# A change to a kernel

A Trainium2 kernel in raw Bass. Each change is traced through the code before it is run; then its result is given, and at the end why.

## The inputs

From the reference program:

~~~python
kernel_name = 'mk_gps_d1_gnn_r8_06b73c'
~~~

The reference program's inputs, by name, type and shape:

~~~text
x: float32 [12500, 256]
src: int32 [200000]
dst: int32 [200000]
L0_gnn_W: float32 [256, 256]
L0_gnn_att_src: float32 [4, 64]
L0_gnn_att_dst: float32 [4, 64]
L0_gnn_bias: float32 [256]
L0_mix_w_qkv: float32 [256, 768]
L0_mix_b_qkv: float32 [768]
L0_mix_kln_g: float32 [32]
L0_mix_kln_b: float32 [32]
L0_mix_vln_g: float32 [32]
L0_mix_vln_b: float32 [32]
L0_mix_w1: float32 [256, 256]
L0_mix_b1: float32 [256]
L0_mix_w2: float32 [256, 256]
L0_mix_b2: float32 [256]
L0_ffn_attention_mask: float32 [8, 1, 1, 512]
L0_ffn_wr: float32 [256, 1]
L0_ffn_br: float32 [1]
L0_ffn_w1: float32 [256, 1024]
L0_ffn_b1: float32 [1024]
L0_ffn_w2: float32 [1024, 256]
L0_ffn_b2: float32 [256]
~~~

## The kernel

This version passes the check below. Parts that the changes do not touch are left out, as marked.

~~~python
import numpy as np
import concourse.bass as bass
from concourse import mybir
from contextlib import ExitStack
FP32 = mybir.dt.float32
BF16 = mybir.dt.bfloat16
I32 = mybir.dt.int32
I16 = mybir.dt.int16
ALU = mybir.AluOpType
ACT = mybir.ActivationFunctionType
AX = mybir.AxisListType.X
P = 128
# ... lines 13 to 19 left out
def ds(start, size):
    return bass.ds(start, size)
class Chain:
    def __init__(self, eng, sem, base=0):
        self.eng, self.sem, self.base, self.n = eng, sem, base, 0
# ... lines 25 to 28 left out
def gps_kernel(nc, n_nodes, n_edges, x, src, dst, Wg, att_src, att_dst, g_bias, w_qkv, b_qkv, kln_g, kln_b,
# ... lines 30 to 34 left out
    NPAD = x.shape[0]
    NB = NPAD // P
    NP = NB // 2
# ... lines 38 to 41 left out
    K_SEL = max(1, int(0.5 * n_nodes)) - 1
    NQ = -(-K_SEL // (2 * P))
# ... lines 44 to 59 left out
    GB = 7
# ... lines 61 to 65 left out
    DUMMY = float(NPAD)
    assert NB == 2 * NP and NP % 2 == 1 and NQ % 2 == 1 and n_edges <= EP and NB % GB == 0 and NB > FLAT[-2]
    assert NT <= P * SJ and NT % SJ == 0 and NIX <= 1024 and FIXED < NPRX and NP == 2 * FIXED + 1 and NB < P - 1
    assert KVC % 2 == 0 and W % IT == 0 and 0 < NKA < NK0 and NK0 % 2 == 1
    ctx = ExitStack()
    with ctx:
        def sb(name, shape, dt=FP32):
            return ctx.enter_context(nc.sbuf_tensor(name, shape, dt))
        def sem(name):
            return ctx.enter_context(nc.semaphore(name))
        tab_d = nc.dram_tensor("tab_d", [NPAD + 1, TR], FP32).ap()
        xnT_d = nc.dram_tensor("xnT_d", [NP, P, 2 * 2 * P], FP32).ap()
        pair_d = nc.dram_tensor("pair_d", [EP + P, 2], I32).ap()
        rows_d = nc.dram_tensor("rows_d", [NPAD, RW], FP32).ap()
        accP_d = nc.dram_tensor("accP_d", [(NB + 2) * P, ROW], FP32).ap()
# ... lines 81 to 87 stand in the diff
        iota_f = sb("iota_f", [P, P])
        pcol = sb("pcol", [P, 1])
        ident = sb("ident", [P, P])
        ones = sb("ones", [P, P])
        stat = sb("stat", [P, NB, 2])
        wnode = sb("wnode", [P, NB])
        kvw = sb("kvw", [P, 2, 2 * D])
        bkv = sb("bkv", [P, 2 * D])
        valid_last = sb("valid_last", [P, 1])
        block_base = sb("block_base", [P, NB])
        pos_i = sb("pos_i", [P, NB], I32)
        nodeP = sb("nodeP", [P, NB + 1, 2 * HG + 2])
        sidxF = sb("sidxF", [P, NSX], I16)
        penI = sb("penI", [P, NIX], BF16)
        itab = sb("itab", [1, NIX + NB + 4 * NPRX + 10], I32)
        FB0, ST0, MI0 = NIX, NIX + NB, NIX + NB + 4 * NPRX + 2
        G = sb("G", [P, 2, CT, ROW])
        sidx = sb("sidx", [P, 2, CT], I32)
# ... lines 106 to 116 left out
        def piece(n, p=P):
            a = work[0:p, o[0]:o[0] + n]
            o[0] += n
            return a
        U1, U2, U4, U3 = CT * HG, IC * HG, HG, IC * HG
        U = piece(U1 + U2 + U4 + U3)
        We = bank[6][:, 0:U1 + U2 + U4]
        Wa = piece(4 * ACT_G * HG)
        GW = HG * (IC + 1)
        penF = piece(GW + 1)
        L0, fw, bw = piece(GW), piece(GW), piece(GW)
        mI = piece(IC * HG)
        sng = piece(1)
        assert o[0] <= WORK
        o[0] = 0
        hm, hs = piece(HG), piece(HG)
        hU = piece(HT * HG + 2 * HG)
        hW = piece(HT * HG + HG)
        hoff = piece(1)
        hval, hidxF = piece(HT), piece(HT)
        hsum = piece(ROW)
        tix, hidx = piece(1).bitcast(I32), piece(HT).bitcast(I32)
        hwin = piece(2 * HT).bitcast(I32)
# ... lines 140 to 143 left out
        def gpiece(n):
            a = Gf[:, go[0]:go[0] + n]
            go[0] += n
            return a
# ... lines 148 to 177 left out
            sem("vhv"), sem("vho"), sem("tix_ready"), sem("hwin_in"), sem("hidx_ready"), sem("hrow_in"), sem("hu_ready"),
            sem("hw_ready"), sem("heavy_done"))
        pace = sem("pace")
        mw_in, mw_pe, mw_dve = sem("mw_in"), sem("mw_pe"), sem("mw_dve")
        xtm_in, xm_ld, mix_out = ([sem(f"{n}{s}") for s in (0, 1)] for n in ("xtm_in", "xm_ld", "mix_out"))
        m_up, m_act, m_down, mix_ready, t3_ready = (sem("m_up"), sem("m_act"), sem("m_down"), sem("mix_ready"), sem("t3_ready"))
        n_in = [sem("n_in0"), sem("n_in1")]
        h_mm, h_act, o_mm, e_out, rec_ready, u_scaled, t_ready, sc_ready, x_scaled, x_read = (
            sem("h_mm"), sem("h_act"), sem("o_mm"), sem("e_out"), sem("rec_ready"), sem("u_scaled"), sem("t_ready"),
            sem("sc_ready"), sem("x_scaled"), sem("x_read"))
        x_ready = sem("x_ready")
        v_var, v_std = sem("v_var"), sem("v_std")
        z_ready, b_ready, vna, vnp, vnw, zs_ready = (
            sem("z_ready"), sem("b_ready"), sem("vna"), sem("vnp"), sem("vnw"), sem("zs_ready"))
# ... lines 192 to 199 stand in the diff
            sem("f_up"), sem("f_act"), sem("f_down"), sem("f_y"), [sem("f_out0"), sem("f_out1")], sem("vff"))
        block = ctx.enter_context(nc.Block())
        def settled(eng, semaphore, value):
            eng.wait_ge(semaphore, value)
            eng.sem_inc(pace, 1)
        def barrier(eng, n):
            eng.drain().then_inc(bar, 1)
            eng.wait_ge(bar, 5 * n)
        go[0] = 0
        rowN = gpiece(NB * RW).rearrange("p (b w) -> p b w", w=RW)
        wcat = gpiece(2 * ROW).rearrange("p (c n) -> p c n", c=2)
        attb = gpiece(2 * D).rearrange("p (a n) -> p a n", a=2)
        wtmp = gpiece(2 * D).rearrange("p (a n) -> p a n", a=2)
        wraw = gpiece(2 * 3 * D).rearrange("p (c n) -> p c n", c=2)
        braw = gpiece(3 * D)
        wmean = gpiece(48)
        gbB = gpiece(ROW)
        cntw = gpiece(2 * GB * P).bitcast(I32).rearrange("p (a b e) -> p a b e", a=2, b=GB)
        win = gpiece(3 * GB * W * 2).bitcast(I32).rearrange("p (a b w k) -> p a b w k", a=3, b=GB, k=2)
        hit = gpiece(GB * P)
        pr_s, pr_d = gpiece(NT).bitcast(I32), gpiece(NT).bitcast(I32)
        assert go[0] <= 2 * CT * ROW
        ao = [0]
        def apiece(n):
            a = accf[:, ao[0]:ao[0] + n]
# ... lines 225 to 232 left out
        iotaI = apiece(NIX).bitcast(I32)
        pcolI = apiece(1).bitcast(I32)
        iota_w = apiece(NIX)
        samp = apiece(SJ).bitcast(I32)
        hiI, loI = apiece(SJ).bitcast(I32), apiece(SJ).bitcast(I32)
# ... lines 238 to 240 left out
        idxT = apiece(NB).bitcast(I32)
        tileF, cntF = apiece(NB + 1), apiece(NB + 1)
        base128, nval, nmatch, rsF, deg, key = (apiece(NB) for _ in range(6))
        rs_i = apiece(NB).bitcast(I32)
# ... lines 245 to 254 left out
        nbI = apiece(2).bitcast(I32)
# ... lines 256 to 262 left out
        pr = oneh[:, 0:2 * NT].bitcast(I32).rearrange("p (t k) -> p t k", k=2)
        pr_end = apiece(2).bitcast(I32)
# ... lines 265 to 267 left out
        tab_v = tab_d[0:NPAD].rearrange("(q t p) n -> q p t n", t=2, p=P)
# ... lines 269 to 275 left out
        R2 = (NP - 1) // 2
# ... lines 277 to 293 left out
        def mpiece(n):
            a = accf[:, mo[0]:mo[0] + n]
# ... lines 296 to 315 left out
        def two_slots():
            return gpiece(2 * 2 * D).rearrange("p (s t n) -> p s t n", s=2, t=2)
        xpl, xm_in, t1, t2, uu, x2, zz, bb = (two_slots() for _ in range(8))
        junk = gpiece(D)
        var2 = gpiece(4)
        bst2 = gpiece(12)
        mv2 = gpiece(8).rearrange("p (s t k) -> p s t k", s=2, t=2)
        dsum = gpiece(2 * HG).rearrange("p (t h) -> p t h", t=2)
        rec, wrc = (gpiece(4 * HG).rearrange("p (s t h) -> p s t h", s=2, t=2) for _ in range(2))
        assert go[0] <= 2 * CT * ROW
        def load_mix(sp):
# ... lines 327 to 339 left out
            for k, a in ((0, vln_g), (1, vln_b)):
                sp.dma_start(vrow[:, k, :], a[None, :].to_broadcast([P, CM])).then_inc(mw_in, 16)
            sp.dma_start(b2row[0:1, :], m_b2[None, :]).then_inc(mw_in, 16)
            sp.dma_start(wrr, f_wr.rearrange("d o -> o d").to_broadcast([P, D])).then_inc(mw_in, 16)
            sp.dma_start(brc, f_br[None, :].to_broadcast([P, 1])).then_inc(mw_in, 16)
        MW = 16 * (4 + 2 * (1 + P // CM) + 2 * (P // CM) + 2 + 3)
        def mix_weights_dve(dve, lk):
# ... lines 347 to 357 left out
            gain = vrow[:, None, 0, :].to_broadcast([P, P // CM, CM])
            bias = vrow[:, None, 1, :].to_broadcast([P, P // CM, CM])
            def hv(a):
                return a.rearrange("p (h n) -> p h n", n=CM)
            for c in (0, 1):
# ... lines 363 to 371 left out
                for h in range(P // CM):
                    r = slice(h * CM, (h + 1) * CM)
# ... lines 374 to 417 left out
        def node_load(sp, q, s):
            sp.dma_start(xm_in[:, s, :, :], mix_v[ds(q, 1)].rearrange("a p t n -> p (a t) n")).then_inc(n_in[s], 16)
            sp.dma_start(xpl[:, s, :, :], tab_v[ds(q, 1)].rearrange("a p t n -> p (a t) n")[:, :, 0:D]).then_inc(n_in[s], 16)
        def node_loads(sp):
            def store(q, s):
                settled(sp, b_ready, q + 3)
                for view, rows in ((z_v, zz), (base_v, bb), (out_v, bb)):
                    sp.dma_start(view[ds(q, 1)].rearrange("a p t n -> p (a t) n"), rows[:, s, :, :]).then_inc(b_out[s], 16)
# ... lines 426 to 430 left out
            with sp.Fori(0, R2 - 1) as r:
# ... lines 432 to 436 left out
            for s in (0, 1):
                sp.wait_ge(b_out[s], 48 * (R2 + 2 - s))
        def node_steps(eng, step):
            step(0, 0, 0, True)
            step(1, 1, 0, True)
            with eng.Fori(1, R2 - 1) as r:
                step(2 * r, 0, r, True)
                step(2 * r + 1, 1, r, True)
            step(NP - 3, 0, R2 - 1, True)
            step(NP - 2, 1, R2 - 1, True)
            step(NP - 1, 0, R2, False)
        def heads(a):
            return a.rearrange("p t (h n) -> p t h n", h=HG)
        def wide(a):
            return a[:, :, :, None].to_broadcast([P, 2, HG, CG])
        def node_dve(dve):
            v = nc.vector
            KNA, KNB, KNW = 5, 5, 2
            def weights_of(q, s, r):
                ck = Chain(dve, vna, KNA * q)
                dve.wait_ge(own_in[s], 32 * r + 32)
                aq = acc[:, ds(2 * q, 2), D:ROW]
# ... lines 459 to 470 left out
            def node_weight(q, s):
                wk = Chain(dve, vnw, KNW * q)
                dve.wait_ge(z_ready, q + 1)
                for t in (0, 1):
                    wk(v.scalar_tensor_tensor(junk, zz[:, s, t, :], 1.0, wrr, ALU.mult, ALU.mult, accum_out=wnode[:, ds(2 * q + t, 1)]))
# ... lines 476 to 505 left out
        def node_pool(pool):
# ... lines 507 to 509 left out
            def own_sums(q):
                for b in (2 * q, 2 * q + 1):
                    g.indirect_dma_start(out=acc[:, b, :], out_offset=None, in_=accP_d[0:NPAD],
                                         in_offset=bass.IndirectOffsetOnAxis(ap=pos_i[:, b:b + 1], axis=0)).then_inc(own_in[q % 2], 16)
            def scale_sums(q, s):
                pool.wait_ge(rec_ready, q + 1)
                pool.wait_ge(own_in[s], 32 * (q // 2) + 32)
                g.tensor_tensor(heads(uu[:, s]), heads(acc[:, ds(2 * q, 2), 0:D]), wide(rec[:, s]), ALU.mult).then_inc(u_scaled, 1)
            def step(q, s, r, more):
# ... lines 519 to 523 left out
                pool.wait_ge(b_out[s], 48 * r + 48)
# ... lines 525 to 531 left out
        def node_act(act):
            a = nc.scalar
            act.sem_inc(b_out[0], 48)
            act.sem_inc(b_out[1], 48)
# ... lines 536 to 538 left out
            def step(q, s, r, more):
# ... lines 540 to 544 left out
                act.wait_ge(b_out[s], 48 * r + 48)
                for t in (0, 1):
                    last = a.activation(zz[:, s, t, :], x2[:, s, t, :], ACT.Identity, bias=mv2[:, s, t, 0:1], scale=mv2[:, s, t, 1:2])
                last.then_inc(z_ready, 1)
            exponent(0, 0)
            node_steps(act, step)
        o[0] = 0
        wp, cmpb, rank, sel, eqm = (gpiece(NB) for _ in range(5))
        wcnt = piece(8)
        cnt3, bits3, keep3 = piece(3), piece(3), piece(3)
        bits3_i, cand3 = piece(3).bitcast(I32), piece(3).bitcast(I32)
        cmp3 = gpiece(3 * NB).rearrange("p (k b) -> p k b", k=3)
        lower = gpiece(P)
        assert go[0] <= 2 * CT * ROW
        bits = piece(4)
# ... lines 560 to 567 stand in the diff
            cur, cand, bi = bits_i[:, 0:1], bits_i[:, 1:2], bits_i[:, 2:3]
            thr = bits[:, 2:3]
            lastcol = slice(NB - 1, NB)
            lk(v.tensor_scalar(wnode[:, :], wnode[:, :], brc, None, ALU.add))
            lk(v.tensor_scalar(pen_l, valid_last[:, :], -1.0, 3.0 * BIG, ALU.add, ALU.mult))
            lk(v.tensor_scalar(wnode[:, lastcol], wnode[:, lastcol], valid_last[:, :], pen_l, ALU.mult, ALU.add))
            lk(v.tensor_scalar(lower, iota_f[:, 0:P], pcol[:, :], None, ALU.is_gt))
            lk(v.tensor_scalar(cmpb, wnode[:, :], 0.0, None, ALU.is_ge))
            lk(v.tensor_reduce(cnt, cmpb, AX, ALU.add))
            v.sem_inc(cnt_ready, 1)
            dve.wait_ge(cnt_sum, 1)
            lk(v.tensor_scalar(c0, bank[3][:, 0:1], float(K_SEL), None, ALU.is_ge))
            lk(v.tensor_scalar(sg, c0, 2.0, -1.0, ALU.mult, ALU.add))
            lk(v.tensor_scalar(kp, c0, float(2 * K_SEL - n_nodes - 1), float(n_nodes - K_SEL + 1), ALU.mult, ALU.add))
            lk(v.tensor_scalar(wp, wnode[:, :], sg, None, ALU.mult))
# ... lines 583 to 587 left out
            with dve.Fori(0, 15) as j:
                ck = Chain(dve, vth, KTH * j)
                ck(v.tensor_copy(bits3_i, bits3))
                ck(v.tensor_tensor(cand3, bits3_i, cur.to_broadcast([P, 3]), ALU.bitwise_or))
                ck(v.tensor_tensor(cmp3, wp[:, None, :].to_broadcast([P, 3, NB]), cand3.bitcast(FP32)[:, :, None].to_broadcast([P, 3, NB]), ALU.is_ge))
                ck(v.tensor_reduce(cnt3, cmp3, AX, ALU.add))
                v.sem_inc(cnt_ready, 1)
# ... lines 595 to 605 left out
            v.sem_inc(cnt_ready, 1)
# ... lines 607 to 610 left out
            lk(v.tensor_scalar(sel, wnode[:, :], thr, None, ALU.is_gt))
            lk(v.tensor_scalar(eqm, wnode[:, :], thr, None, ALU.is_equal))
            lk(v.tensor_reduce(cnt, sel, AX, ALU.add))
            v.sem_inc(cnt_ready, 1)
            dve.wait_ge(cnt_sum, 18)
            lk(v.tensor_scalar(need, bank[3][:, 0:1], -1.0, float(K_SEL), ALU.mult, ALU.add))
            tot = bank[4][:, 0:NB]
            lk(v.tensor_copy(cmpb, tot))
            lk(v.memset(wp, 0.0))
            lk(v.tensor_tensor_scan(rank, cmpb, wp, 0.0, ALU.add, ALU.add))
            lk(v.tensor_tensor(rank, rank, cmpb, ALU.subtract))
            lk(v.tensor_tensor(rank, rank, bank[5][:, 0:NB], ALU.add))
            lk(v.tensor_scalar(rank, rank, need, None, ALU.is_lt))
            lk(v.tensor_tensor(eqm, eqm, rank, ALU.mult))
# ... lines 625 to 631 stand in the diff
            lk(v.tensor_tensor(before, before, cmpb, ALU.subtract))
            lk(v.tensor_tensor(before, before, bank[5][:, 0:NB], ALU.add))
            lk(v.tensor_tensor(cmpb, node_id, before, ALU.subtract))
            lk(v.tensor_scalar(cmpb, cmpb, float(K_SEL), None, ALU.add))
            lk(v.tensor_tensor(before, before, cmpb, ALU.subtract))
# ... lines 637 to 644 stand in the diff
            te.matmul(bank[3][:, 0:1], ones[:, :], wcnt[:, 0:1], start=True, stop=True).then_inc(cnt_sum, 1)
            with pe.Fori(0, 15) as j:
                pe.wait_ge(cnt_ready, j + 2)
                te.matmul(bank[3][:, 0:3], ones[:, :], cnt3, start=True, stop=True).then_inc(cnt_sum, 1)
            pe.wait_ge(cnt_ready, 17)
            te.matmul(bank[3][:, 0:1], ones[:, :], wcnt[:, 0:1], start=True, stop=True).then_inc(cnt_sum, 1)
            pe.wait_ge(cnt_ready, 18)
            te.matmul(bank[4][:, 0:NB], ones[:, :], eqm, start=True, stop=True)
            te.matmul(bank[5][:, 0:NB], lower, eqm, start=True, stop=True)
            te.matmul(bank[3][:, 0:1], ones[:, :], wcnt[:, 0:1], start=True, stop=True).then_inc(cnt_sum, 1)
            pe.wait_ge(cnt_ready, 19)
            te.matmul(bank[4][:, 0:NB], ones[:, :], sel, start=True, stop=True)
            te.matmul(bank[5][:, 0:NB], lower, sel, start=True, stop=True).then_inc(cnt_sum, 1)
        go[0] = 0
        w1f = gpiece(2 * FH).rearrange("p (k n) -> p k n", k=2)
        w2f = gpiece(FC * D).rearrange("p (k n) -> p k n", k=FC)
        b1f = gpiece(FC)
        b2f = gpiece(D)
        hf = gpiece(2 * FC * D).rearrange("p (s f n) -> p s f n", s=2, f=FC)
# ... lines 664 to 692 stand in the diff
            pool.wait_ge(z_turned, 1)
            gather(zl, z_d, 2, z_in)
            for q in range(NQ):
                if q + 3 < NQ:
                    pool.wait_ge(z_turned, q + 2)
                    gather(zl, z_d, q + 3, z_in)
                pool.wait_ge(f_y, q + 1)
                if q:
                    pool.wait_ge(f_out[1 - q % 2], 32 * ((q + 1) // 2))
                    pool.sem_inc(y_stored, 1)
                for t in (0, 1):
                    g.indirect_dma_start(out=out, out_offset=rows_at(q, t), in_=yo[:, q % 2, t, :], in_offset=None).then_inc(f_out[q % 2], 16)
                if q + 2 < NQ:
                    gather(bl, base_d, q + 2, b_in)
            for s in (0, 1):
                pool.wait_ge(f_out[s], 32 * (RF + 1 - s))
        def ffn_pe(pe):
            te = nc.tensor
            pe.wait_ge(f_in, 64)
            def turn(q, s, u):
                pe.wait_ge(z_in[s], 32 * u + 32)
                if not isinstance(q, int) or q:
                    pe.wait_ge(zt_ready, q)
# ... lines 716 to 718 left out
                last.then_inc(z_turned, 1)
            def up(q, s, first=False):
                pe.wait_ge(zt_ready, q + 1)
# ... lines 722 to 749 left out
            up(NQ - 1, 0)
            down(NQ - 2, 1)
            pe.wait_ge(f_y, NQ - 2)
            down(NQ - 1, 0)
        def ffn_act(act):
            a = nc.scalar
            act.wait_ge(f_in, 64)
# ... lines 757 to 770 left out
            body(NQ - 1, 0, False)
        def ffn_dve(dve, lk):
            v = nc.vector
            dve.wait_ge(f_in, 64)
            KFF = 3
            def keep_z(q, s):
                dve.wait_ge(z_turned, q + 1)
                if not isinstance(q, int) or q >= 2:
                    dve.wait_ge(f_up, 4 * q - 4)
                v.tensor_copy(zt[:, s], bank[7][:, :].rearrange("p (k n) -> p k n", k=2)).then_inc(zt_ready, 1)
            def body(q, s, r, more=True):
                if more:
                    keep_z(q + 2, s)
                ck = Chain(dve, vff, KFF * q)
                dve.wait_ge(f_down, q + 1)
                ck(v.tensor_tensor(ty, bank[5 + s][:, :].rearrange("p (t n) -> p t n", t=2),
                                   b2f[:, None, :].to_broadcast([P, 2, D]), ALU.add))
# ... lines 788 to 794 stand in the diff
            keep_z(1, 1)
            body(0, 0, 0)
            with dve.Fori(1, RF) as r:
                body(2 * r - 1, 1, r - 1)
                body(2 * r, 0, r)
            body(NQ - 2, 1, RF - 1, False)
            body(NQ - 1, 0, RF, False)
        def load_blocks(eng, kind, first, n):
            eng.sem_inc(pace, 1)
            _, regs = nc.values_load_multi_w_load_instructions(itab[0:1, ds(first, n)], engines=[kind], min_val=0, max_val=NB)
            return regs
        def load_limits(eng):
            eng.sem_inc(pace, 1)
            pairs = eng.value_load(itab[0:1, MI0:MI0 + 1], min_val=FIXED + 1, max_val=NPRX)
# ... lines 809 to 816 left out
        def _(sp):
            sp.wait_ge(smp_memset, 1)
            sp.dma_start(samp[0:NT // SJ, :], dst[0:EP].rearrange("(p j e) -> p j e", j=SJ, e=P)[:, :, 0],
                         allow_slow_non_contiguous=True).then_inc(ld_s, 16)
            sp.dma_start(wcat[:, :, 0:D], Wg.rearrange("(c p) n -> p c n", p=P)).then_inc(ld_w, 16)
            sp.dma_start(attb[:, 0, :], att_src.rearrange("h c -> (h c)")[None, :].to_broadcast([P, D])).then_inc(ld_w, 16)
            sp.dma_start(attb[:, 1, :], att_dst.rearrange("h c -> (h c)")[None, :].to_broadcast([P, D])).then_inc(ld_w, 16)
            sp.dma_start(gbB[:, 0:D], g_bias[None, :].to_broadcast([P, D])).then_inc(ld_w, 16)
# ... lines 825 to 831 left out
            sp.dma_start(braw, b_qkv[None, :].to_broadcast([P, 3 * D])).then_inc(ld_kv, 16)
# ... lines 833 to 835 left out
            sp.dma_start(tab_d[NPAD:NPAD + 1], drow[0:1, :]).then_inc(dummy_out, 16)
# ... lines 837 to 862 left out
            def load_xt(q):
                sp.dma_start(xtk, xnT_d[ds(q, 1)].rearrange("a p (k n) -> p (a k) n", k=2)).then_inc(xtk_in, 16)
# ... lines 865 to 870 left out
            for g, (lo, hi) in enumerate(zip(FLAT, FLAT[1:])):
# ... lines 872 to 882 left out
            def store_block(b):
                n = nc.snap(stored, engines=[mybir.EngineType.SP], min_val=1, max_val=4 * NB)
                sp.dma_start(accP_v[ds(b, 1)].rearrange("a p r -> p (a r)"), acc[:, ds(b, 1), :].rearrange("p a r -> p (a r)")).then_inc(acc_out, 16)
# ... lines 886 to 889 left out
            def load_turned(m, k):
                sp.dma_start(xtm[k], xnT_d[ds(m, 1)].rearrange("a p (k n) -> p (a k) n", k=2)).then_inc(xtm_in[k], 16)
            def load_raw(m, k):
                sp.dma_start(xm[:, k], x_v[ds(m, 1)].rearrange("a p t n -> p (a t) n")).then_inc(xm_ld[k], 16)
            def keep_sums(c, s, u, mode, following=0):
# ... lines 895 to 908 left out
                lo = sp.value_load(itab[0:1, ds(ST0 + 2 * c, 1)], min_val=0, max_val=NB + 1)
                hi = sp.value_load(itab[0:1, ds(ST0 + 2 * c + 1, 1)], min_val=1, max_val=NB + 2)
# ... lines 911 to 917 left out
                for m, k in pairs_in(c, mode):
                    settled(sp, mix_ready, m + 3)
                    sp.dma_start(mix_v[ds(m, 1)].rearrange("a p t n -> p (a t) n"), xm[:, k]).then_inc(mix_out[k], 16)
# ... lines 921 to 939 left out
            for q in (0, 1):
                node_load(sp, q, q)
            total = nc.snap(stored, engines=[mybir.EngineType.SP], min_val=1, max_val=4 * NB)
            sp.wait_ge(acc_out, total * 16)
            sp.sem_inc(pace, 1)
            sp.wait_ge(heavy_done, 1)
            sp.sem_inc(pace, 1)
            lo, hi, _ = load_heavy(sp)
            with sp.Fori(lo, hi) as b:
                store_block(nc.s_assert_within(b, 0, NB, skip_runtime_bounds_check_because="block tables hold no other values"))
            total = nc.snap(stored, engines=[mybir.EngineType.SP], min_val=1, max_val=4 * NB)
            sp.wait_ge(acc_out, total * 16)
            for s in (0, 1):
                sp.wait_ge(mix_out[s], 16 * (FIXED + 1 - s))
# ... lines 954 to 960 stand in the diff
            g = nc.gpsimd
            g.iota(iotaI, [[1, NIX]], base=0, channel_multiplier=0).then_inc(iota_done, 1)
            g.iota(pcolI, [[0, 1]], base=0, channel_multiplier=1).then_inc(iota_done, 1)
            pool.wait_ge(tile_ready, 1)
            for k in range(NGB):
                if k >= 2:
                    pool.wait_ge(cnt_used, k - 1)
                for b in range(GB):
                    g.indirect_dma_start(out=cntw[:, k % 2, b, :], out_offset=None, in_=dst_rows,
                                         in_offset=bass.IndirectOffsetOnAxis(ap=idxT[:, k * GB + b:k * GB + b + 1], axis=0)).then_inc(cnt_in[k % 2], 16)
            pool.wait_ge(pair_out, 32)
            for k in range(NGB):
                pool.wait_ge(rs_ready, k + 1)
                if k >= 3:
                    pool.wait_ge(win_used, k - 2)
                for b in range(GB):
                    g.indirect_dma_start(out=win[:, k % 3, b].rearrange("p w k -> p (w k)"), out_offset=None, in_=pair_d,
                                         in_offset=bass.IndirectOffsetOnAxis(ap=rs_i[:, k * GB + b:k * GB + b + 1], axis=0)).then_inc(win_in[k % 3], 16)
            pool.wait_ge(row_ready, NP)
            for k in range(NGB):
                pool.wait_ge(rows_done, k + 1)
                for b in range(k * GB, k * GB + GB):
                    g.indirect_dma_start(out=rows_d, out_offset=bass.IndirectOffsetOnAxis(ap=pos_i[:, b:b + 1], axis=0),
                                         in_=rowN[:, b, :], in_offset=None).then_inc(row_out, 16)
# ... lines 985 to 989 left out
            def gather(c, s, wait_free):
                pool.wait_ge(sidx_ready, c + 1)
                pool.sem_inc(pace, 1)
                for t in range(CT):
# ... lines 994 to 996 left out
                    g.indirect_dma_start(
                        out=G[:, s, t, 0:TR], out_offset=None, in_=tab_d,
                        in_offset=bass.IndirectOffsetOnAxis(ap=sidx[:, s, t:t + 1], axis=0)).then_inc(rows_in[s], 16)
# ... lines 1000 to 1011 left out
            done = pool.alloc_register("heavy_seen")
            pool.reg_mov(done, 0)
            with pool.Fori(lo, hi) as b:
                with pool.Fori(0, nwin) as w:
                    n = nc.snap(done, engines=[mybir.EngineType.Pool], min_val=0, max_val=1 << 20)
                    pool.wait_ge(tix_ready, n + 1)
                    pool.sem_inc(pace, 1)
                    g.indirect_dma_start(out=hwin, out_offset=None, in_=pair_d,
                                         in_offset=bass.IndirectOffsetOnAxis(ap=tix, axis=0)).then_inc(hwin_in, 16)
                    pool.wait_ge(hidx_ready, n + 1)
                    pool.sem_inc(pace, 1)
                    for t in range(HT):
                        g.indirect_dma_start(out=G[:, 0, t, 0:TR], out_offset=None, in_=tab_d,
                                             in_offset=bass.IndirectOffsetOnAxis(ap=hidx[:, t:t + 1], axis=0)).then_inc(hrow_in, 16)
# ... lines 1026 to 1032 stand in the diff
            v = nc.vector
            lk = Chain(dve, vch)
            v.memset(samp, 1 << 20).then_inc(smp_memset, 1)
            dve.wait_ge(iota_done, 2)
            lk(v.tensor_copy(iota_w, iotaI))
            lk(v.tensor_copy(iota_f[:, :], iotaI[:, 0:P]))
            lk(v.tensor_copy(pcol[:, :], pcolI))
            dve.wait_ge(ld_s, 16)
            lk(v.tensor_scalar(hiI, samp, 7, None, ALU.arith_shift_right))
            lk(v.tensor_scalar(loI, samp, P - 1, None, ALU.bitwise_and))
            lk(v.tensor_copy(hiF, hiI))
            lk(v.tensor_copy(loF, loI))
            v.memset(ones[:, :], 1.0)
            v.tensor_tensor(above, iota_w[:, None, 0:NB].to_broadcast([P, SJ, NB]), hiF[:, :, None].to_broadcast([P, SJ, NB]), ALU.is_gt)
            v.tensor_tensor(same, iota_w[:, None, 0:NB].to_broadcast([P, SJ, NB]), hiF[:, :, None].to_broadcast([P, SJ, NB]), ALU.is_equal)
            lk(v.tensor_tensor(under, iota_f[:, None, :].to_broadcast([P, SJ, P]), loF[:, :, None].to_broadcast([P, SJ, P]), ALU.is_gt))
            v.tensor_reduce(gsum, above.rearrange("p j b -> p b j"), AX, ALU.add).then_inc(ix_dve, 1)
            v.memset(zb[:, :], 0.0)
            lk(v.tensor_scalar(ident[:, :], iota_f[:, 0:P], pcol[:, :], None, ALU.is_equal))
# ... lines 1052 to 1055 left out
            lastcol = slice(NB - 1, NB)
# ... lines 1057 to 1081 left out
            lk(v.tensor_scalar(shift, iota_f[:, :], 1.0, pcol[:, :], ALU.add, ALU.is_equal))
            lk(v.tensor_scalar(wrap, iota_f[:, :], -float(P - 1), pcol[:, :], ALU.add, ALU.is_equal))
            lk(v.tensor_scalar(lowm, iota_f[:, :], pcol[:, :], None, ALU.is_gt))
            lk(v.tensor_scalar(incl, iota_f[:, :], pcol[:, :], None, ALU.is_ge))
            lk(v.tensor_scalar(ltb, iota_f[:, 0:NB + 1], pcol[:, :], None, ALU.is_gt))
            lk(v.tensor_copy(rowN[:, :, RW - 1], nmatch))
            def centre(dst_ap, raw):
                parts = raw.rearrange("p (h n) -> p h n", h=HM)
                for kind in (0, 1):
# ... lines 1091 to 1094 left out
                    lk(v.tensor_tensor(dst_ap[:, D * kind:D * (kind + 1)].rearrange("p (h n) -> p h n", h=HM), a,
                                       m[:, :, None].to_broadcast([P, HM, CM]), ALU.subtract))
# ... lines 1097 to 1122 left out
            def count_edges(k):
                dve.wait_ge(cnt_in[k % 2], 16 * GB * (k // 2 + 1))
                h3 = hit.rearrange("p (b e) -> p b e", b=GB)
                v.tensor_tensor(h3, cntw[:, k % 2], of(nval, k)[:, :, None].to_broadcast([P, GB, P]), ALU.is_lt).then_inc(cnt_used, 1)
# ... lines 1127 to 1130 left out
            def list_edges(k):
                dve.wait_ge(win_in[k % 3], 16 * GB * (k // 3 + 1))
                ok = hit[:, 0:GB * W].rearrange("p (b w) -> p b w", b=GB)
                lk(v.tensor_tensor(ok, win[:, k % 3, :, :, 1], of(nmatch, k)[:, :, None].to_broadcast([P, GB, W]), ALU.is_equal))
# ... lines 1135 to 1140 left out
            def keys():
# ... lines 1142 to 1149 left out
                lk(v.tensor_tensor(oneh.rearrange("p (k b) -> p k b", b=NB), key[:, None, :].to_broadcast([P, KB, NB]),
                                   iota_w[:, 0:KB, None].to_broadcast([P, KB, NB]), ALU.is_equal))
# ... lines 1152 to 1159 left out
            hbI, totI, mwI = (bsmall[0:1, 10 + i:11 + i].bitcast(I32) for i in range(3))
            def place_nodes():
# ... lines 1162 to 1169 left out
                lk(v.tensor_scalar(nbI[:, 1:2], nbI[:, 0:1], 1, None, ALU.arith_shift_right))
# ... lines 1171 to 1177 left out
            def rank_keys():
                c3 = csum.rearrange("p (k b) -> p k b", b=NB)
                lk(v.tensor_tensor(c3, c3, kbase[:, :, None].to_broadcast([P, KB, NB]), ALU.add))
# ... lines 1181 to 1184 left out
            def item_ends():
# ... lines 1186 to 1192 left out
                lk(v.tensor_scalar(totI, totI, 5, None, ALU.arith_shift_right))
# ... lines 1194 to 1196 left out
                lk(v.tensor_scalar(hbI, hbI, 7, None, ALU.arith_shift_right))
# ... lines 1198 to 1202 left out
                lk(v.tensor_scalar(mwI, mwI, 2, None, ALU.arith_shift_right))
# ... lines 1204 to 1208 left out
            def item_blocks():
# ... lines 1210 to 1221 left out
                lk(v.tensor_tensor(pend, lo, hi, ALU.is_equal))
# ... lines 1223 to 1270 left out
            def stage(c, s):
                v.tensor_copy(sidx[:, s, :], sidxF[:, ds(c * CT, CT)]).then_inc(sidx_ready, 1)
# ... lines 1273 to 1287 left out
            def norm_kv(q, s, roots, kk):
                dve.wait_ge(kv_std, roots)
                kk(v.tensor_scalar(sng, block_base[:, ds(2 * q + 1, 1)], pcol[:, :], float(n_nodes), ALU.add, ALU.is_lt))
                kk(v.reciprocal(rs[:, s], rs[:, s]))
                kk(v.tensor_scalar(rs[:, s, 1, :], rs[:, s, 1, :], sng, None, ALU.mult))
                for t in (0, 1):
                    part = kv_at[s][:, t, :].rearrange("p (g n) -> p g n", n=CM)
                    last = v.tensor_tensor(part, part, rs[:, s, t, :][:, :, None].to_broadcast([P, 16, CM]), ALU.mult)
# ... lines 1296 to 1309 left out
            v.memset(accf, 0.0)
# ... lines 1311 to 1320 left out
            def weigh(c, s, ck):
# ... lines 1322 to 1324 left out
                v.tensor_copy(penFh[:, :, 1:], penI[:, None, ds(c * IC, IC)].to_broadcast([P, HG, IC]))
# ... lines 1326 to 1331 left out
                v.tensor_tensor(Uv, gs.rearrange("p (i k) h -> p i k h", k=IT), dst_[:, :, None, :].to_broadcast([P, IC, IT, HG]), ALU.add)
# ... lines 1333 to 1337 left out
                v.tensor_tensor(Uv, Uv, u3[:, :, None, :].to_broadcast([P, IC, IT, HG]), ALU.subtract)
# ... lines 1339 to 1341 left out
            def scale_rows(c, s):
# ... lines 1343 to 1345 left out
                v.scalar_tensor_tensor(own, penI[:, ds(c * IC, IC)][:, :, None].to_broadcast([P, IC, HG]), -1.0 / PEN, W2, ALU.mult, ALU.mult)
                gm = G[:, s, :, 0:D].rearrange("p t (h n) -> p t h n", h=HG)
                return gm
            def scale_group(gm, k):
                q4 = slice(k * 4, k * 4 + 4)
                v.tensor_tensor(gm[:, q4], gm[:, q4], W1[:, q4][:, :, :, None].to_broadcast([P, 4, HG, CG]), ALU.mult).then_inc(g_ready, 1)
            def rescale(c, b):
                fk = Chain(dve, vfac, 2 * c)
                dve.wait_ge(sum_added, IC * c + NSB)
                am = acc[:, ds(b, 1), 0:D].rearrange("p a (h n) -> p (a h) n", h=HG)
                at = acc[:, ds(b, 1), D:ROW].rearrange("p a (k h) -> p (a k) h", h=HG)
                v.tensor_tensor(am, am, fac[:, :, None].to_broadcast([P, HG, CG]), ALU.mult).then_inc(vfac, 1)
                v.tensor_tensor(at, at, fac[:, None, :].to_broadcast([P, 2, HG]), ALU.mult).then_inc(vfac, 1)
                dve.wait_ge(vfac, 2 * c + 2)
            def add_sum(c, i, b):
                dve.wait_ge(sum_added, IC * c + i + NSB)
                dve.wait_ge(oe_used, IC * c + i + 1)
                a = acc[:, ds(b, 1), :].rearrange("p a r -> p (a r)")
# ... lines 1364 to 1368 left out
            def edge_step(c, s, u, mode):
# ... lines 1370 to 1375 left out
                for m, k in pairs_in(c, mode):
                    v.tensor_copy(sc1[:, k], stat[:, ds(2 * m, 2), :]).then_inc(sc_ready, 1)
# ... lines 1378 to 1425 left out
            with dve.Fori(lo, hi) as b:
                b = nc.s_assert_within(b, 0, NB, skip_runtime_bounds_check_because="block tables hold no other values")
                row = nodeP[:, ds(b, 1), :].rearrange("p a k -> p (a k)")
                a = acc[:, ds(b, 1), :].rearrange("p a r -> p (a r)")
# ... lines 1430 to 1440 left out
                with dve.Fori(0, nwin) as w:
# ... lines 1442 to 1448 left out
                    hk(v.tensor_scalar(hval, hw3[:, :, 1], row[:, NV + 1:NV + 2], None, ALU.is_equal))
# ... lines 1450 to 1454 left out
                    v.tensor_tensor(h1, gs, row[:, None, HG:NV].to_broadcast([P, HT, HG]), ALU.add)
# ... lines 1456 to 1459 left out
                    hk(v.tensor_tensor(h1, h1, hnew[:, None, :].to_broadcast([P, HT, HG]), ALU.subtract))
                    hk(v.tensor_tensor(hold, hold, hnew, ALU.subtract))
                    v.sem_inc(hu_ready, 1)
                    dve.wait_ge(hw_ready, n + 1)
                    hk(v.tensor_copy(gs, hW1))
                    gm = G[:, 0, 0:HT, 0:D].rearrange("p t (h n) -> p t h n", h=HG)
                    hk(v.tensor_tensor(gm, gm, hW1[:, :, :, None].to_broadcast([P, HT, HG, CG]), ALU.mult))
                    hk(v.tensor_reduce(hsum, G[:, 0, 0:HT, :].rearrange("p t n -> p n t"), AX, ALU.add))
                    am = a[:, 0:D].rearrange("p (h n) -> p h n", h=HG)
                    at = a[:, D:ROW].rearrange("p (k h) -> p k h", h=HG)
                    hk(v.tensor_tensor(am, am, hfac[:, :, None].to_broadcast([P, HG, CG]), ALU.mult))
                    hk(v.tensor_tensor(at, at, hfac[:, None, :].to_broadcast([P, 2, HG]), ALU.mult))
                    hk(v.tensor_tensor(a, a, hsum, ALU.add))
                    assert hk.n == KHV, hk.n
                    dve.reg_mov(done, n + 1)
            v.sem_inc(heavy_done, 1)
# ... lines 1476 to 1482 stand in the diff
            a = nc.scalar
            def std(q):
                act.wait_ge(x_var, q + 1)
                a.activation(var[:, q % 2, 2:4], var[:, q % 2, 0:2], ACT.Sqrt).then_inc(x_std, 1)
            def norm(q):
                act.wait_ge(ns_ready, q + 1)
                if q >= 2:
                    act.wait_ge(xn_T, q - 1)
                for t in (0, 1):
                    last = a.activation(xn[:, q % 2, t, :], xin[:, q % 4, t, :], ACT.Identity,
                                        bias=stat[:, 2 * q + t, 0:1], scale=stat[:, 2 * q + t, 1:2])
                last.then_inc(xn_ready, 1)
            def turned(q):
                act.wait_ge(xn_T, q + 1)
# ... lines 1497 to 1535 left out
            for g, (lo, hi) in enumerate(zip(FLAT, FLAT[1:])):
# ... lines 1537 to 1539 left out
                for k in range(hi - lo):
                    fk(a.copy(sidxF[:, ds(at[k], W)], stg[:, lo + k, :]))
                act.sem_inc(flat_done, 1)
            Wa3 = Wa.rearrange("p (t h) -> p t h", h=HG)
            own_u = slice((CT - 4 * ACT_G) * HG, U1)
            def node_terms(c, s):
                at = load_blocks(act, mybir.EngineType.Activation, c * IC, IC)
                for i in range(IC):
                    last = a.copy(nv[:, s, i, :], nodeP[:, ds(at[i], 1), 0:NV].rearrange("p a k -> p (a k)"))
# ... lines 1549 to 1582 left out
                for m, k in pairs_in(c, mode):
                    hidden(m, k)
                for m, k in pairs_in(c, mode):
                    scale_x(m, k, c)
                node_terms(c + 1, 1 - s)
            chunks(act, load_limits(act), edge_act)
            lo, hi, nwin = load_heavy(act)
            done = act.alloc_register("heavy_seen")
            act.reg_mov(done, 0)
            with act.Fori(lo, hi) as b:
                with act.Fori(0, nwin) as w:
                    n = nc.snap(done, engines=[mybir.EngineType.Activation], min_val=0, max_val=1 << 20)
                    act.wait_ge(hu_ready, n + 1)
                    a.activation(hW, hU[:, 0:HT * HG + HG], ACT.Exp).then_inc(hw_ready, 1)
# ... lines 1597 to 1603 stand in the diff
            te = nc.tensor
            pe.wait_ge(ix_dve, 1)
            te.matmul(bank[0][:, 0:NB], ones[:, :], gsum, start=True, stop=False)
            for j in range(SJ):
                last = te.matmul(bank[0][:, 0:NB], under[:, j, :], same[:, j, :], start=False, stop=(j == SJ - 1))
            last.then_inc(ix_pe, 1)
            def next_starts():
                pe.wait_ge(ix_dve, 2)
                for at, vals in ((0, tileF), (P, cntF)):
                    te.matmul(bank[0][:, at:at + NB], shift, vals[:, 0:NB], start=True, stop=False)
                    last = te.matmul(bank[0][:, at:at + NB], wrap, vals[:, 1:NB + 1], start=False, stop=True)
                last.then_inc(ix_pe, 1)
            def bin_starts():
                pe.wait_ge(ix_dve, 3)
# ... lines 1618 to 1723 left out
                    kv_sums(q, 0)
                    kv_sums(q + 1, 1)
                if mode == "fold0":
                    mix_weights_pe(pe)
                if mode == "fold1":
                    mix_weights_pe3(pe)
                for m, k in pairs_in(c, mode):
                    mix_down(m, k)
            for q in range(NK0):
                kv_product(q)
                if q:
                    kv_sums(q - 1, (q - 1) % 2)
            kv_sums(NK0 - 1, (NK0 - 1) % 2)
# ... lines 1737 to 1743 stand in the diff
        "L0_ffn_br", "L0_ffn_w1", "L0_ffn_b1", "L0_ffn_w2", "L0_ffn_b2"]
def kernel(**inputs):
    import concourse.bacc as bacc
    from concourse.bass_utils import run_bass_kernel_spmd
    nc = bacc.Bacc("TRN2", target_bir_lowering=False, num_devices=1)
    x = np.asarray(inputs["x"])
    src, dst = np.asarray(inputs["src"]), np.asarray(inputs["dst"])
    n, e = x.shape[0], src.shape[0]
    npad = -(-n // P) * P
    ep = -(-e // (P * CT)) * (P * CT)
    arrays = {"x_in": np.zeros((npad, x.shape[1]), x.dtype), "src_in": np.zeros((ep,), src.dtype),
              "dst_in": np.full((ep + 2,), npad - 1, dst.dtype)}
    arrays["x_in"][:n] = x
# ... lines 1757 to 1761 left out
    args = [nc.dram_tensor(k, a.shape, mybir.dt.from_np(a.dtype), kind="ExternalInput").ap() for k, a in arrays.items()]
    out = nc.dram_tensor("out", (npad, x.shape[1]), FP32, kind="ExternalOutput").ap()
# ... lines 1764 to 1766 left out
~~~

## The check

Each version is built for the chip and then run in the instruction-level simulator with its race detector on. The run must end, and the outputs must be finite and agree with the reference within bounds. A version can fail by a data race, a semaphore race, a deadlock, NaN or inf, wrong values, a read of memory that it has not written, or a refusal by the build. The simulator fills memory that was never written with NaN and refuses most reads of bytes that still belong to an earlier tile.

## Change 1, to the kernel above

~~~diff
--- before.py
+++ after.py
@@ -81,7 +81,6 @@
         mix_d = nc.dram_tensor("mix_d", [NPAD, D], FP32).ap()
         z_d = nc.dram_tensor("z_d", [NPAD, D], FP32).ap()
         base_d = nc.dram_tensor("base_d", [NPAD, D], FP32).ap()
-        perm_d = nc.dram_tensor("perm_d", [NPAD, 2], FP32).ap()
         bank = [ctx.enter_context(nc.psum_tensor(f"bank{i}", [P, 512], FP32)) for i in range(8)]
         accf = sb("acc", [P, (NB + 2) * ROW])[:, :]
         acc = accf.rearrange("p (b r) -> p b r", r=ROW)
@@ -192,8 +191,8 @@
         b_out = [sem("b_out0"), sem("b_out1")]
         vth, cnt_ready, cnt_sum = sem("vth"), sem("cnt_ready"), sem("cnt_sum")
         y_stored = sem("y_stored")
-        f_in, perm_out, perm_in, z_turned, zt_ready = (
-            sem("f_in"), sem("perm_out"), sem("perm_in"), sem("z_turned"), sem("zt_ready"))
+        f_in, hot_ready, val_ready, perm_mm, perm_ready, z_turned, zt_ready = (
+            sem("f_in"), sem("hot_ready"), sem("val_ready"), sem("perm_mm"), sem("perm_ready"), sem("z_turned"), sem("zt_ready"))
         z_in = [sem("z_in0"), sem("z_in1")]
         b_in = [sem("b_in0"), sem("b_in1")]
         f_up, f_act, f_down, f_y, f_out, vff = (
@@ -560,8 +559,24 @@
         bits_i = piece(4).bitcast(I32)
         place = piece(NB)
         place_i = piece(NB).bitcast(I32)
-        entry = piece(2 * NB).rearrange("p (b k) -> p b k", k=2)
+        wsel = piece(NB)
+        part_i = piece(NB).bitcast(I32)
+        part_of, tile_of = piece(NB), piece(NB)
         assert o[0] <= WORK
+        NT2 = 2 * NQ
+        GP = 14
+        po = [0]
+        def ppiece(n):
+            a = accf[:, po[0]:po[0] + n]
+            po[0] += n
+            return a
+        hot = ppiece(2 * GP * P).rearrange("p (s b n) -> p s b n", s=2, b=GP)
+        hit_t = ppiece(2 * GP * NT2).rearrange("p (s b n) -> p s b n", s=2, b=GP)
+        vals = ppiece(2 * GP * 2 * NT2).rearrange("p (s b k n) -> p s b k n", s=2, b=GP, k=2)
+        node_id = ppiece(NB)
+        perm_i = ppiece(2 * NT2).bitcast(I32).rearrange("p (k n) -> p k n", k=2)
+        perm_w = ppiece(NT2)
+        low_i, low_f, odd_f = ppiece(NT2).bitcast(I32), ppiece(NT2), ppiece(NT2)
         def threshold_dve(dve, lk):
             v = nc.vector
             cnt, c0, sg, kp, pen_l, need = (wcnt[:, i:i + 1] for i in range(6))
@@ -625,7 +640,7 @@
             lk(v.tensor_tensor(sel, sel, eqm, ALU.add))
             v.sem_inc(cnt_ready, 1)
             dve.wait_ge(cnt_sum, 19)
-            node_id, before = eqm, rank
+            before = rank
             lk(v.tensor_scalar(node_id, block_base[:, :], pcol[:, :], None, ALU.add))
             lk(v.tensor_copy(cmpb, bank[4][:, 0:NB]))
             lk(v.tensor_tensor_scan(before, cmpb, wp, 0.0, ALU.add, ALU.add))
@@ -637,8 +652,42 @@
             lk(v.tensor_tensor(before, before, sel, ALU.mult))
             lk(v.tensor_tensor(place, before, cmpb, ALU.add))
             lk(v.tensor_copy(place_i, place))
-            lk(v.tensor_copy(entry[:, :, 0].bitcast(I32), node_id))
-            lk(v.tensor_tensor(entry[:, :, 1], wnode[:, :], sel, ALU.mult))
+            lk(v.tensor_tensor(wsel, wnode[:, :], sel, ALU.mult))
+            lk(v.tensor_scalar(part_i, place_i, P - 1, None, ALU.bitwise_and))
+            lk(v.tensor_copy(part_of, part_i))
+            lk(v.tensor_scalar(part_i, place_i, 7, None, ALU.arith_shift_right))
+            lk(v.tensor_copy(tile_of, part_i))
+            for g in range(NB // GP):
+                s, r = g % 2, slice(g * GP, g * GP + GP)
+                if g >= 2:
+                    dve.wait_ge(perm_mm, g - 1)
+                v.tensor_tensor(hit_t[:, s], iota_f[:, None, 0:NT2].to_broadcast([P, GP, NT2]),
+                                tile_of[:, r, None].to_broadcast([P, GP, NT2]), ALU.is_equal).then_inc(hot_ready, 1)
+                v.tensor_tensor(hot[:, s], iota_f[:, None, :].to_broadcast([P, GP, P]),
+                                part_of[:, r, None].to_broadcast([P, GP, P]), ALU.is_equal).then_inc(hot_ready, 1)
+            dve.wait_ge(perm_mm, NB // GP)
+            got = bank[6][:, 0:2 * NT2].rearrange("p (k n) -> p k n", k=2)
+            v.tensor_copy(perm_w, got[:, 1, :])
+            lk(v.tensor_copy(perm_i[:, 0, :], got[:, 0, :]))
+            v.sem_inc(perm_ready, 1)
+        def perm_pool(pool):
+            g_ = nc.gpsimd
+            for g in range(NB // GP):
+                s, r = g % 2, slice(g * GP, g * GP + GP)
+                pool.wait_ge(hot_ready, 2 * g + 1)
+                for j, value in enumerate((node_id, wsel)):
+                    last = g_.tensor_tensor(vals[:, s, :, j, :], hit_t[:, s], value[:, r, None].to_broadcast([P, GP, NT2]), ALU.mult)
+                last.then_inc(val_ready, 1)
+        def perm_pe(pe):
+            te = nc.tensor
+            for g in range(NB // GP):
+                s = g % 2
+                pe.wait_ge(hot_ready, 2 * g + 2)
+                pe.wait_ge(val_ready, g + 1)
+                for b in range(GP):
+                    last = te.matmul(bank[6][:, 0:2 * NT2], hot[:, s, b, :], vals[:, s, b].rearrange("p k n -> p (k n)"),
+                                     start=(g == 0 and b == 0), stop=(g == NB // GP - 1 and b == GP - 1))
+                last.then_inc(perm_mm, 1)
         def threshold_pe(pe):
             te = nc.tensor
             pe.wait_ge(cnt_ready, 1)
@@ -664,29 +713,22 @@
         zl, bl, yo = (gpiece(2 * 2 * D).rearrange("p (s t n) -> p s t n", s=2, t=2) for _ in range(3))
         zt = gpiece(2 * 2 * D).rearrange("p (s k n) -> p s k n", s=2, k=2)
         ty = gpiece(2 * D).rearrange("p (t n) -> p t n", t=2)
-        perm = gpiece(4 * NQ).rearrange("p (t k) -> p t k", k=2)
         assert go[0] <= 2 * CT * ROW
         def ffn_dma(sp):
             sp.dma_start(w1f, f_w1.rearrange("(k p) n -> p k n", p=P)).then_inc(f_in, 16)
             sp.dma_start(w2f, f_w2.rearrange("(k p) n -> p k n", p=P)).then_inc(f_in, 16)
             sp.dma_start(b1f, f_b1.rearrange("(k p) -> p k", p=P), allow_slow_non_contiguous=True).then_inc(f_in, 16)
             sp.dma_start(b2f, f_b2[None, :].to_broadcast([P, D])).then_inc(f_in, 16)
-            sp.wait_ge(perm_out, 16 * NB)
-            sp.dma_start(perm, perm_d[0:2 * NQ * P].rearrange("(t p) k -> p t k", p=P),
-                         allow_slow_non_contiguous=True).then_inc(perm_in, 16)
         RF = (NQ - 1) // 2
         def rows_at(q, t):
-            return bass.IndirectOffsetOnAxis(ap=perm[:, 2 * q + t, 0:1].bitcast(I32), axis=0)
+            return bass.IndirectOffsetOnAxis(ap=perm_i[:, 0, 2 * q + t:2 * q + t + 1], axis=0)
         def ffn_pool(pool):
             g = nc.gpsimd
-            for b in range(NB):
-                g.indirect_dma_start(out=perm_d, out_offset=bass.IndirectOffsetOnAxis(ap=place_i[:, b:b + 1], axis=0),
-                                     in_=entry[:, b, :], in_offset=None).then_inc(perm_out, 16)
             def gather(rows, table, q, signal):
                 for t in (0, 1):
                     g.indirect_dma_start(out=rows[:, q % 2, t, :], out_offset=None, in_=table, in_offset=rows_at(q, t)).then_inc(signal[q % 2], 16)
             pool.sem_inc(y_stored, 2)
-            pool.wait_ge(perm_in, 16)
+            pool.wait_ge(perm_ready, 1)
             for q in (0, 1):
                 gather(zl, z_d, q, z_in)
                 gather(bl, base_d, q, b_in)
@@ -788,7 +830,7 @@
                 dve.wait_ge(b_in[s], 32 * r + 32)
                 dve.wait_ge(y_stored, q + 1)
                 for t in (0, 1):
-                    ck(v.scalar_tensor_tensor(yo[:, s, t, :], ty[:, t, :], perm[:, ds(2 * q + t, 1), 1], bl[:, s, t, :], ALU.mult, ALU.add))
+                    ck(v.scalar_tensor_tensor(yo[:, s, t, :], ty[:, t, :], perm_w[:, ds(2 * q + t, 1)], bl[:, s, t, :], ALU.mult, ALU.add))
                 v.sem_inc(f_y, 1)
                 assert ck.n == KFF
             keep_z(0, 0)
@@ -954,7 +996,7 @@
             sp.sem_inc(acc_ready, 1)
             barrier(sp, 1)
             node_loads(sp)
-            barrier(sp, 2)
+            sp.wait_ge(cnt_ready, 1)
             ffn_dma(sp)
         @block.gpsimd
         def _(pool):
@@ -1026,7 +1068,7 @@
                     pool.reg_mov(done, n + 1)
             barrier(pool, 1)
             node_pool(pool)
-            barrier(pool, 2)
+            perm_pool(pool)
             ffn_pool(pool)
         @block.vector
         def _(dve):
@@ -1476,7 +1518,6 @@
             barrier(dve, 1)
             node_dve(dve)
             threshold_dve(dve, lk)
-            barrier(dve, 2)
             ffn_dve(dve, lk)
         @block.scalar
         def _(act):
@@ -1597,7 +1638,6 @@
                     act.reg_mov(done, n + 1)
             barrier(act, 1)
             node_act(act)
-            barrier(act, 2)
             ffn_act(act)
         @block.tensor
         def _(pe):
@@ -1737,7 +1777,7 @@
             chunks(pe, load_limits(pe), edge_pe)
             barrier(pe, 1)
             threshold_pe(pe)
-            barrier(pe, 2)
+            perm_pe(pe)
             ffn_pe(pe)
 _F32 = ["L0_gnn_W", "L0_gnn_att_src", "L0_gnn_att_dst", "L0_gnn_bias", "L0_mix_w_qkv", "L0_mix_b_qkv", "L0_mix_kln_g",
         "L0_mix_kln_b", "L0_mix_vln_g", "L0_mix_vln_b", "L0_mix_w1", "L0_mix_b1", "L0_mix_w2", "L0_mix_b2", "L0_ffn_wr",
~~~

### Trace

1. Hunks in order.
- `perm_d` (DRAM) goes.
- Semaphores `perm_out`, `perm_in` go; `hot_ready`, `val_ready`, `perm_mm`, `perm_ready` come.
- `entry` goes; `wsel`, `part_i`, `part_of`, `tile_of` come in `work`. `hot`, `hit_t`, `vals`, `node_id`, `perm_i`, `perm_w` and three unused pieces come in `accf` from offset 0.
- `node_id` no longer aliases `eqm`.
- The tail of `threshold_dve` builds one-hots; new `perm_pool` and `perm_pe` accumulate in `bank[6]`.
- `ffn_dma` loses its `perm` load; `rows_at`, `ffn_pool` and the final multiply use the on-chip permutation.
- `barrier(…, 2)` leaves all five engines. SP waits `cnt_ready >= 1`, Pool runs `perm_pool`, PE runs `perm_pe`, and DVE and ACT get nothing.

2. Does the new arithmetic give the same permutation? `place` is a rank below `K_SEL` for selected nodes and `K_SEL` plus a rank for the others, so it is one-to-one over the padded nodes. `part_of = place & 127` and `tile_of = place >> 7`, both in the integer form already used for `hiI` and `loI`. For one node block, `hot[p, m]` selects partition m and `vals[p, k, n]` is the value where tile equals n. The matmul contracts over p, so row m, column n of `bank[6]` receives the id and weight of the one node with place 128n + m. Other tiles match nothing in `iota_f[:, None, 0:NT2]`. This is what `perm_d` viewed as `(t p) k -> p t k` held. `wsel` is `wnode * sel`, as before. The values agree.

3. Do the groups cover all blocks? The kernel asserts `NB % GB == 0` with GB = 7 and `NB == 2 * NP`, so 14 divides NB and `NB // GP` loses nothing.

4. Buffer rotation. For g = 0 and 1, DVE writes slots 0 and 1 freely, with `hot_ready` going 1, 2, 3, 4. Pool waits 1 and 3, PE waits 2 and 4. For g = 2, DVE waits `perm_mm >= 1`, meaning group 0's matmuls are done; PE had waited `val_ready >= 1`, so Pool has also finished reading `hit_t` slot 0. Pool rewrites `vals` slot 0 only after `hot_ready >= 5`, which lies behind that same wait. The last group follows the same rule, and `dve.wait_ge(perm_mm, NB // GP)` is met by the final group. Each of these semaphores has one incrementing engine, so no ambiguous increment appears, and the waits above form no cycle.

5. Two Pool multiplies share one increment, on the second. The Trainium skill's page on the GPSIMD engine says cores may run ahead of each other, but a completion counts all eight cores and each core runs its share in order, so the second's completion covers the first. Neither multiply reads the other's output. Operands are SBUF only, legal for Pool.

6. PSUM. `bank[6]` columns 0 to 2·NT2 hold one open group: start only at g = 0, b = 0, stop at the end. No other matmul runs on PE meanwhile. Its width fits a bank because NT2 tiles cannot exceed the fewer than 127 blocks, giving under 256 columns. DVE reads after the last `perm_mm`. The FFN's use of `bank[5 + s]` follows z gathers, which follow `perm_ready`, so it comes after DVE's copies.

7. Is `accf` free? `own_sums` lands there during the node phase, but DVE waits `own_in` and Pool's `scale_sums` feeds DVE through `u_scaled`. The new pieces are first written after `cnt_sum` 19. `brc` and `wrr` have had their last use by then, wherever they are placed. Closed by DVE's own order.

8. SP's earlier weight load. `w1f`, `w2f`, `b1f`, `b2f` start at G offset 0. With FC = 4 (`f_up, 4 * q - 4`) and D = 256 (`bank[7]` split in two) they take 1024 + 1024 + 4 + 256 = 2308 words. The eight `two_slots` take 8192 words, and the threshold pieces come after those, out of reach. The node readers of the low words are finished: DVE increments `cnt_ready` after `node_dve`, `z_ready` and `u_scaled` cover ACT and Pool, and SP's own stores are drained by `sp.wait_ge(b_out[s], 48 * (R2 + 2 - s))`. No fault here.

9. What else did barrier 2 order? SP stored `z_v`, `base_v` and `out_v` inside `node_loads`, then waited for all of `b_out`, then entered the barrier. Pool's gathers from `z_d` and `base_d` came after that barrier. Now `ffn_pool` does `pool.wait_ge(perm_ready, 1)` and at once `gather(zl, z_d, q, z_in)` and `gather(bl, base_d, q, b_in)` for q = 0 and 1.

10. Does some other wait of Pool cover the last stores? In `node_pool`, `pool.wait_ge(b_out[s], 48 * r + 48)` includes ACT's initial 48. At step NP - 1 (s = 0, r = R2) it demands 48·R2 + 48, which is R2 stores on slot 0; slot 0 has R2 + 1, so pair NP - 1 is outside. At step NP - 2 (s = 1, r = R2 - 1) it demands 48·R2, which is R2 - 1 stores; slot 1 has R2, so pair NP - 2 is outside. ACT has the same bound.

11. Does `perm_ready` carry it? Its chain is DVE, `perm_mm`, PE, `val_ready`, `hot_ready`, `cnt_sum`, `cnt_ready`. SP increments none of these; SP only waits on `cnt_ready`. SP's later `f_in` does come after its `b_out` wait, and PE, ACT and DVE wait on it, but Pool does not wait on it before these gathers. Parts of `node_dve` are left out, and a wait there for the final `b_out` cannot be excluded; no printed line has one.

12. So the gathers of `z_d` and `base_d` can, by the semaphores, run while the two last pairs are still being stored. The Trainium skill's DMA page states that only a completion semaphore orders one DMA's read after another's write. The threshold's sixteen rounds make an actual overlap unlikely in time, so values would probably be right, yet nothing orders the accesses.

13. The scatter to `out`: it waits `f_y`, which follows DVE's `f_in` wait, hence SP's `b_out` wait. That pair stays ordered.

14. Weighing: arithmetic, rotation, PSUM and space hold. One ordering, lost with the second barrier, is not restored for Pool: stores of `z_d` and `base_d` against the first gathers. The forecast is a DRAM data race; the main doubts are the unprinted node lines and the large time gap between the accesses.

Verdict before the run: it fails with a data race (chance of passing: 29 in 100).

### Result

The version failed with a data race.

~~~text
RaceCondition: Single-core race (core 0)
WRITE(G) without proper synchronization with prior op READ(G) that updates b_out0 to 1248, but this WRITE only waited on b_out0 >= 1200. Both are SDMA packets (numbered per (queue, engine) ring, over the whole run, in the order their producers registered them): prior is packets on HWDGE queue of SP (qSPDynamicHW) engines 0,1,2,3,4,5,6,7,8,9,10,11,12,13,14,15 (#733 on engine 0); current is packets on SWDGE queue 0 (qPoolDynamic) engines 0,1,2,3,4,5,6,7,8,9,10,11,12,13,14,15 (#2029 on engine 0): different DMA queues, and nothing but a waited semaphore orders packets across queues. Remedy: wait t [cut]
Prior Instruction I-1454 :  SP DMACopy out=[dt.float32@out_set+3145728:[[256, 128], [32768, 2], [1, 256]]] in=[dt.float32@G_set+8224:[[16896, 128], [256, 2], [1, 256]]] queue=qSPDynamicHW mode=Copy oob_is_err=True cce_op=AluOpType.bypass single_packet=False ant_dge_precooked=True  update:S[b_out0]+=16
Current Instruction I-3974 :  PL DMACopy out=[dt.float32@G_set+8456:[[16896, 128], [1, 256]]] in=[dt.float32@z_d_set:[[256, 12544], [1, 256]], dt.int32@acc_set+7882:[[26400, 128], [1, 1]], R[Pool_last_index_3972]] queue=qPoolDynamic mode=Copy oob_is_err=True cce_op=AluOpType.bypass single_packet=False ant_dge_precooked=False  update:S[z_in0]+=16
~~~

## Trying a fix

Step 12 found the missing order from the last stores to Pool's first gathers, but named DRAM; the message shows the same gap in `G`. Prior is SP's store to `out` at `G` + 8224, raising `b_out0` to 1248; current is the gather from `z_d` into `G` + 8456. Each row has 256 words, and the store spans two, so the gather overwrites words still being read. Pool itself waited only for 1200, because its last slot 0 wait is 48 * R2 + 48, with R2 = 24. Dropping `barrier(pool, 2)` set this off; `perm_ready` does not carry SP's final wait. The message's remedy is cut. Waiting for both final `b_out` counts in `ffn_pool`, before any gather, covers `G`, `z_d` and `base_d` and leaves `perm_pool` free.

~~~diff
--- before.py
+++ after.py
@@ -730,4 +730,6 @@
             pool.sem_inc(y_stored, 2)
             pool.wait_ge(perm_ready, 1)
+            for s in (0, 1):
+                pool.wait_ge(b_out[s], 48 * (R2 + 2 - s))
             for q in (0, 1):
                 gather(zl, z_d, q, z_in)
~~~

The new waits ask for 1248 on slot 0 and 1200 on slot 1, the totals SP itself awaits, so every store has finished reading `G` and writing DRAM before a gather starts. SP's stores need nothing from `ffn_pool`, so no cycle arises, and no space is added. The remaining risk is a second ordering lost with the barrier, in the early weight loads or left-out node lines; the printed waits of PE, ACT and DVE appear sufficient. Chance of passing: 85 in 100.

The patched version passed the check.

The patched version passed, which bears out that Pool lacked the full `b_out` counts, and no second fault showed in this check; it was not run on a chip. The message names slot 0 alone, and the two waits were added together, so the run does not show that slot 1's is needed. The patch cures the fault: the new waits stand in front of every FFN gather. It gives up only the overlap of those first gathers with the last stores. `perm_pool` still runs ahead of the new waits.

## Why change 1 failed

The deciding rule is that nothing but a waited completion semaphore orders a DMA that SP issued before a later DMA on a different queue. It is in the message and on the Trainium skill's DMA page. It holds for a write over words that an earlier DMA still reads as well as for a read of what it wrote.

Before the change, the second barrier held Pool until SP had passed its `b_out` waits; after it, no printed wait does so before the first gathers. A chip is therefore exposed too, though the long threshold phase makes an actual overlap unlikely (not run).

The trace in hindsight. Steps 9 to 11 decided it: the lost barrier, and Pool's wait one store short on each slot. The count in step 10 holds.

Steps 9 and 12 looked at DRAM alone, and step 14 named "stores of `z_d` and `base_d` against the first gathers". The patched version's wait orders those stores and gathers too, but the reported pair is in SBUF. Step 14 is false where it says that "space" holds: `zl`, from word 8456 of `G`, lies over the rows of `bb` from word 8224 that SP's last store to `out` may still be reading.

Step 8 is false in "With FC = 4" and "2308 words". If `w1f` through `hf` fill `G` from word 0 up to `zl`, with FH = 128 · FC as the `b1f` load suggests, they take 1025 · FC + 256 words. The message puts `zl` at 8456, so FC is 8 and the four weight pieces take 4360 words. The step also tested only the weights against the node slots, and not `zl`.

The doubt in step 11 about left-out `node_dve` lines is settled: no wait there brought Pool the final count.

To carry over. When a barrier is replaced by narrower semaphores, list each DMA issued before it and check that a later conflicting access to the same bytes, by a DMA or by an engine, comes after a wait for the full completion count. The engine that starts the access may take that wait itself, or another engine may take it and pass the order on by a semaphore, as `f_in` and `f_y` do in step 13. The check covers both DRAM that will be read and reused SBUF that will be overwritten.
